# A change to a kernel

A Trainium2 kernel in Tile for eight cores. Each change is traced through the code before it is run; then its result is given, and at the end why.

## The inputs

From the reference program:

~~~python
kernel_name = 'mk_xattn_ffn_d1_seqx_r4_8b2873'
~~~

The reference program's inputs, by name, type and shape, before any split over the cores:

~~~text
x: bfloat16 [32, 128, 256]
ctx_768: bfloat16 [32, 128, 192]
L0_xattn_Wq: bfloat16 [256, 256]
L0_xattn_bq: bfloat16 [256]
L0_xattn_Wk: bfloat16 [192, 256]
L0_xattn_bk: bfloat16 [256]
L0_xattn_Wv: bfloat16 [192, 256]
L0_xattn_bv: bfloat16 [256]
L0_xattn_Wo: bfloat16 [256, 256]
L0_xattn_bo: bfloat16 [256]
L0_ffn_clip_x: bfloat16 [1]
L0_ffn_clip_down: bfloat16 [1]
L0_ffn_w_gate: bfloat16 [704, 256]
L0_ffn_w_up: bfloat16 [704, 256]
L0_ffn_w_down: bfloat16 [256, 704]
~~~

## The kernel

This version passes the check below.

~~~python
import numpy as np
from concourse.libnrt import get_dma_mask_from_physical, logical_to_physical_core_id
import concourse.tile as tile
from concourse import bass, mybir
F32 = mybir.dt.float32
BF16 = mybir.dt.bfloat16
I8 = mybir.dt.int8
AF = mybir.ActivationFunctionType
OP = mybir.AluOpType
AX = mybir.AxisListType
ET = mybir.EngineType
GROUPS = [list(range(8))]
B, T, C, CK, H, D, I = 4, 128, 256, 192, 16, 16, 704
NT = B * T
IR = I // 8
HR = C // 8
ITILES = [(t, 128) for t in range(5)] + [(5, 64)]
MAGIC = 12582912.0
EPS = 1e-5
def input_shard_spec():
    ax = ("core_a", "core_b", "hbm")
    return {
        "x": (ax, None, None),
        "ctx_768": (ax, None, None),
        "L0_ffn_w_gate": (ax, None),
        "L0_ffn_w_up": (ax, None),
        "L0_ffn_w_down": (ax, None),
    }
def kernel(tc, ins, outs):
    nc = tc.nc
    out = outs[0]
    from contextlib import ExitStack
    V, A, P, PE = nc.vector, nc.scalar, nc.gpsimd, nc.tensor
    with ExitStack() as es:
        cst = es.enter_context(tc.sbuf_pool(name="cst", bufs=1))
        sb = es.enter_context(tc.sbuf_pool(name="sb", bufs=1))
        wk = es.enter_context(tc.sbuf_pool(name="wk", bufs=3))
        es.enter_context(tc.manual_schedule(engines={ET.PE, ET.Activation, ET.DVE, ET.Pool, ET.SP}))
        xt = [cst.tile([128, 2, C], BF16, name=f"xt{h}") for h in range(2)]
        ct = [cst.tile([128, 2, CK], BF16, name=f"ct{h}") for h in range(2)]
        wq = cst.tile([128, 2, C], BF16, name="wq")
        bq = cst.tile([1, C], BF16, name="bq")
        wk_ = cst.tile([97, 2, C], BF16, name="wk_")
        wv_ = cst.tile([97, 2, C], BF16, name="wv_")
        wo = cst.tile([128, 2, C], BF16, name="wo")
        bo = cst.tile([128, C], BF16, name="bo")
        clips = cst.tile([1, 2], BF16, name="clips")
        wgu = cst.tile([IR, 2, C], BF16, name="wgu")
        wd = cst.tile([HR, I], BF16, name="wd")
        V.memset(bo[:], 0.0)
        A.dma_start(out=ct[0][:], in_=ins["ctx_768"][0:2].rearrange("b q c -> q b c"))
        nc.sync.dma_start(out=xt[0][:], in_=ins["x"][0:2].rearrange("b q c -> q b c"))
        A.dma_start(out=wk_[0:96, :, :], in_=ins["L0_xattn_Wk"].rearrange("(t p) n -> p t n", p=96))
        nc.sync.dma_start(out=wk_[96:97, 1, :], in_=ins["L0_xattn_bk"][None, :])
        nc.sync.dma_start(out=wq[:], in_=ins["L0_xattn_Wq"].rearrange("(t p) n -> p t n", p=128))
        nc.sync.dma_start(out=bq[:], in_=ins["L0_xattn_bq"][None, :])
        nc.sync.dma_start(out=wv_[0:96, :, :], in_=ins["L0_xattn_Wv"].rearrange("(t p) n -> p t n", p=96))
        nc.sync.dma_start(out=wv_[96:97, 1, :], in_=ins["L0_xattn_bv"][None, :])
        nc.sync.dma_start(out=ct[1][:], in_=ins["ctx_768"][2:4].rearrange("b q c -> q b c"))
        nc.sync.dma_start(out=xt[1][:], in_=ins["x"][2:4].rearrange("b q c -> q b c"))
        nc.sync.dma_start(out=wo[:], in_=ins["L0_xattn_Wo"].rearrange("(t p) n -> p t n", p=128))
        nc.sync.dma_start(out=bo[0:1, :], in_=ins["L0_xattn_bo"][None, :])
        A.preload_act_table_set("natural_log_exp_and_others")
        ident = cst.tile([128, 128], BF16, name="ident")
        identf = cst.tile([128, 128], F32, name="identf")
        mask = cst.tile([128, 2], F32, name="mask")
        warm = cst.tile([128, 512], BF16, name="warm")
        eps_t = cst.tile([128, 1], F32, name="eps_t")
        ones_b = cst.tile([1, 256], BF16, name="ones_b")
        ones_k = cst.tile([128, 128], BF16, name="ones_k")
        cT = sb.tile([97, 2, NT], BF16, name="cT")
        Va = sb.tile([128, B, H, D + 1], BF16, name="Va")
        P.memset(ident[:], 0.0)
        P.affine_select(ident[:], ident[:], [[-1, 128]], OP.not_equal, 1.0, 0, 1)
        V.memset(warm[:], 0.0)
        V.memset(cT[96:97, :, :], 1.0)
        V.memset(eps_t[:], EPS)
        V.memset(ones_b[:], 1.0)
        P.memset(ones_k[:], 1.0)
        V.tensor_reduce(
            mask[:], ident[:].rearrange("p (g a e) -> p a g e", g=4, a=2), AX.XY, OP.add
        )
        P.memset(Va[:, :, :, D : D + 1], 1.0)
        P.dma_start(out=wgu[:, 0, :], in_=ins["L0_ffn_w_gate"][:, :])
        P.dma_start(out=wgu[:, 1, :], in_=ins["L0_ffn_w_up"][:, :])
        P.dma_start(out=wd[:], in_=ins["L0_ffn_w_down"][:, :])
        P.dma_start(out=clips[:, 0:1], in_=ins["L0_ffn_clip_x"][None, :])
        P.dma_start(out=clips[:, 1:2], in_=ins["L0_ffn_clip_down"][None, :])
        P.tensor_copy(identf[:], ident[:])
        xn = sb.tile([128, B, C], BF16, name="xn")
        xnT = sb.tile([128, 2, NT], BF16, name="xnT")
        QT = sb.tile([128, 2, NT], BF16, name="QT")
        Km = sb.tile([128, 2, 2, NT], BF16, name="Km")
        st1 = sb.tile([128, B, 6], F32, name="st1")
        mv1 = sb.tile([128, B, 2], F32, name="mv1")
        rs1 = sb.tile([128, B], F32, name="rs1")
        qb = sb.tile([128, 2], F32, name="qb")
        kraw = sb.tile([128, 2, 2 * T], BF16, name="kraw")
        def rstd_of(rs, mv):
            A.activation(rs, mv, AF.Ln, bias=eps_t[:])
            A.activation(rs, rs, AF.Exp, scale=-0.5)
        x1 = sb.tile([128, B, C], F32, name="x1")
        xn2 = sb.tile([128, B, C], F32, name="xn2")
        amx = sb.tile([128, B + 1], F32, name="amx")
        wdq = sb.tile([HR, I], BF16, name="wdq")
        msg = sb.tile([128, 4, IR], BF16, name="msg")
        msgd = sb.tile([128, 6, HR], BF16, name="msgd")
        ev = sb.tile([128, 4, 8, IR], BF16, name="ev")
        evd = sb.tile([128, 8, 6, HR], BF16, name="evd")
        P.memset(msgd[:], 0.0)
        krow = cst.tile([1, 2, 128], F32, name="krow")
        xq = sb.tile([128, 2, NT], BF16, name="xq")
        xq8 = sb.tile([128, 2, NT], I8, name="xq8")
        xTs = sb.tile([128, 2, 2 * T], F32, name="xTs")
        hT = sb.tile([128, 6, NT], BF16, name="hT")
        amh = sb.tile([128, 2, 6], F32, name="amh")
        V.memset(amh[:], 0.0)
        V.memset(hT[64:128, 5, :], 0.0)
        psA = es.enter_context(tc.psum_pool(name="psA", bufs=1))
        if True:
            def ps(shape, dt, name, tag, bufs):
                return psA.tile(shape, dt, name=name, tag=tag, bufs=bufs)
            misc = lambda shape, dt, name: ps(shape, dt, name, "misc", 3)
            def warm_up(n, w, cols=512):
                for _ in range(n):
                    PE.matmul(w[:, 0:cols], lhsT=warm[:, 0:128], rhs=warm[:, 0:cols], start=True, stop=True)
            def ctx_T(h):
                p = misc([96, 2, 2 * T], BF16, "cps")
                for bb in range(2):
                    for kt in range(2):
                        PE.transpose(p[:, kt, bb * T : (bb + 1) * T], ct[h][:, bb, kt * 96 : (kt + 1) * 96], ident[:])
                A.copy(cT[0:96, :, h * 256 : (h + 1) * 256], p[:])
            def k_mm(h, p, t):
                hs = slice(h * 256, (h + 1) * 256)
                cs = slice(t * 128, (t + 1) * 128)
                PE.matmul(p, lhsT=wk_[0:96, 0, cs], rhs=cT[0:96, 0, hs], start=True, stop=False)
                PE.matmul(p, lhsT=wk_[:, 1, cs], rhs=cT[:, 1, hs], start=False, stop=True)
            def k_evac(h, p, t, par, act):
                o = Km[:, t, par, h * 256 : (h + 1) * 256]
                if act:
                    A.activation(o, p, AF.Copy, scale=mask[:, par : par + 1])
                else:
                    V.tensor_scalar(o, p, mask[:, par : par + 1], None, OP.mult)
            def v_mm(h):
                p = misc([128, 2, C], F32, "vps")
                for bb in range(2):
                    ts = slice((2 * h + bb) * T, (2 * h + bb + 1) * T)
                    PE.matmul(p[:, bb, :], lhsT=cT[0:96, 0, ts], rhs=wv_[0:96, 0, :], start=True, stop=False)
                    PE.matmul(p[:, bb, :], lhsT=cT[:, 1, ts], rhs=wv_[:, 1, :], start=False, stop=True)
                A.copy(Va[:, 2 * h : 2 * h + 2, :, 0:D], p[:].rearrange("p b (h d) -> p b h d", d=D))
            def ln1_stats(h, bb):
                V.bn_stats(st1[:, 2 * h + bb, :], xt[h][:, bb, :])
                V.bn_aggr(mv1[:, 2 * h + bb, :], st1[:, 2 * h + bb, :])
            def ln1_rstd(h):
                rstd_of(rs1[:, 2 * h : 2 * h + 2], mv1[:, 2 * h : 2 * h + 2, 1])
            def x_T(h, p, kt):
                for bb in range(2):
                    PE.transpose(p[:, bb * T : (bb + 1) * T], xn[:, 2 * h + bb, kt * 128 : (kt + 1) * 128], ident[:])
            def q_bias():
                p = ps([128, 2], F32, "qbp", "S", 3)
                for t in range(2):
                    PE.matmul(p[:, t : t + 1], lhsT=bq[:, t * 128 : (t + 1) * 128], rhs=ones_b[:, 0:1], start=True, stop=True)
                V.tensor_scalar(qb[:], p[:], 0.25, None, OP.mult)
            def q_mm(h, p, t):
                hs = slice(h * 256, (h + 1) * 256)
                cs = slice(t * 128, (t + 1) * 128)
                for kt in range(2):
                    PE.matmul(p, lhsT=wq[:, kt, cs], rhs=xnT[:, kt, hs], start=kt == 0, stop=kt == 1)
            U = {}
            def rows(u):
                b, r = divmod(u, 4)
                return slice(b * T, (b + 1) * T), slice(32 * r, 32 * r + 32)
            def scores(us, ut):
                mms = [[], []]
                for u in us:
                    U[u] = {"S": ps([128, 4, T], F32, "S", "S", 3)}
                for u in ut:
                    U[u]["ST"] = ps([128, 4, T], F32, "ST", "ST", 2)
                for t in range(2):
                    for u in us:
                        ts, rs_ = rows(u)
                        mms[t].append((U[u]["S"][:, 2 * t : 2 * t + 2, :], QT[rs_, t, ts], Km[rs_, t, :, ts], dict(start=True, stop=True)))
                    for j in (2 * t, 2 * t + 1):
                        for u in ut:
                            ts, rs_ = rows(u)
                            mms[t].append((
                                U[u]["ST"][:, j, :], Km[rs_, j // 2, j % 2, ts], QT[rs_, j // 2, ts],
                                dict(start=j == 0, stop=False, skip_group_check=True),
                            ))
                for o, l, r_, kw in mms[0] + mms[1]:
                    PE.matmul(o, lhsT=l, rhs=r_, **kw)
            def S_max(u):
                m = wk.tile([128, 4], BF16, name="m", bufs=4)
                V.tensor_reduce(m[:], U[u]["S"][:], AX.X, OP.max, negate=True)
                U[u]["m"] = m
            def m_mm(u):
                ST, m = U[u]["ST"], U[u]["m"]
                for j in range(4):
                    PE.matmul(
                        ST[:, j, :], lhsT=m[:, j : j + 1].to_broadcast([128, 128]), rhs=ident[:],
                        start=False, stop=True, skip_group_check=True,
                    )
            def exp(u):
                PT = wk.tile([128, 4, T], BF16, name="PT", bufs=4)
                A.activation(PT[:], U[u]["ST"][:], AF.Exp)
                U[u]["PT"] = PT
            O, X = {}, {}
            def PV(u):
                b, r = divmod(u, 4)
                if r == 0:
                    O[b] = misc([128, H, D + 1], F32, "O")
                for j in range(4):
                    h = 8 * (j // 2) + 2 * r + (j % 2)
                    PE.matmul(O[b][:, h, :], lhsT=U[u]["PT"][:, j, :], rhs=Va[:, b, h, :], start=True, stop=True)
            def c1_rec(b):
                rec = wk.tile([128, H, 1], F32, name="rec")
                V.reciprocal(rec[:], O[b][:, :, D : D + 1])
                X.setdefault(b, {})["rec"] = rec
            def c1_mul(b):
                On = wk.tile([128, H, D], BF16, name="On")
                V.tensor_tensor(On[:], O[b][:, :, 0:D], X[b]["rec"][:].to_broadcast([128, H, D]), OP.mult)
                X[b]["On"] = On
            def c2(b):
                p = misc([128, 2, T], BF16, "oT_ps")
                oT = wk.tile([128, 2, T], BF16, name="oT")
                On = X[b]["On"][:].rearrange("p h d -> p (h d)")
                for t in range(2):
                    PE.transpose(p[:, t, :], On[:, t * 128 : (t + 1) * 128], ident[:])
                A.copy(oT[:], p[:])
                X[b]["oT"] = oT
            def c3a(b):
                xp = misc([128, C], F32, "xp")
                PE.matmul(xp[:], lhsT=ident[:], rhs=xt[b // 2][:, b % 2, :], start=True, stop=False)
                PE.matmul(xp[:], lhsT=ones_k[:], rhs=bo[:], start=False, stop=False)
                X.setdefault(b, {})["xp"] = xp
            def c3b(b):
                for t in range(2):
                    PE.matmul(X[b]["xp"][:], lhsT=X[b]["oT"][:, t, :], rhs=wo[:, t, :], start=False, stop=t == 1)
            def c4_stats(b):
                X[b]["st"] = wk.tile([128, 6], F32, name="st2")
                V.bn_stats(X[b]["st"][:], X[b]["xp"][:])
            def c4_aggr(b):
                X[b]["mv"] = wk.tile([128, 2], F32, name="mv2")
                V.bn_aggr(X[b]["mv"][:], X[b]["st"][:])
            def c4_copy(b):
                A.copy(x1[:, b, :], X[b]["xp"][:])
            def c4_rstd(b):
                rs2 = wk.tile([128, 1], F32, name="rs2")
                rstd_of(rs2[:], X[b]["mv"][:, 1:2])
                X[b]["rs"] = rs2
            def c4_nb(b):
                nb2 = wk.tile([128, 1], F32, name="nb2")
                V.tensor_scalar(nb2[:], X[b]["mv"][:, 0:1], -1.0, X[b]["rs"][:], OP.mult, OP.mult)
                X[b]["nb"] = nb2
            def c4_xn2(b):
                P.tensor_scalar(xn2[:, b, :], x1[:, b, :], X[b]["rs"][:], X[b]["nb"][:], OP.mult, OP.add)
            def c4_max(b):
                V.tensor_reduce(amx[:, b : b + 1], xn2[:, b, :], AX.X, OP.max, apply_absolute_value=True)
            W = {}
            am = wk.tile([IR, 3], F32, name="am_w", bufs=1)
            sc = wk.tile([IR, 3], F32, name="sc_w", bufs=1)
            inv = wk.tile([IR, 3], F32, name="inv_w", bufs=1)
            V.memset(am[:], 1.0)
            def w_absmax_gu():
                V.tensor_reduce(am[:, 0:2], wgu[:], AX.X, OP.max, apply_absolute_value=True)
            def w_absmax_d():
                V.tensor_reduce(am[0:HR, 2:3], wd[:], AX.X, OP.max, apply_absolute_value=True)
            def w_scale():
                V.tensor_scalar(sc[:], am[:], 1.0 / 127.0, None, OP.mult)
            def w_inv():
                V.reciprocal(inv[:], sc[:])
            gq = sb.tile([IR, 2, C], BF16, name="gq")
            def w_quant():
                for g in range(2):
                    tmp = wk.tile([IR, C], F32, name="tmp_gu", bufs=2)
                    P.tensor_scalar(tmp[:], wgu[:, g, :], inv[:, g : g + 1], MAGIC, OP.mult, OP.add)
                    P.tensor_scalar(gq[:, g, :], tmp[:], -MAGIC, sc[:, g : g + 1], OP.add, OP.mult)
                tmp = wk.tile([HR, I], F32, name="tmp_d", bufs=1)
                P.tensor_scalar(tmp[:], wd[:], inv[0:HR, 2:3], MAGIC, OP.mult, OP.add)
                P.tensor_scalar(wdq[:], tmp[:], -MAGIC, sc[0:HR, 2:3], OP.add, OP.mult)
            def w_T():
                p = misc([128, 4, IR], BF16, "wps")
                for g in range(2):
                    for kt in range(2):
                        PE.transpose(p[:, 2 * g + kt, :], gq[:, g, kt * 128 : (kt + 1) * 128], ident[0:IR, 0:IR])
                A.copy(msg[:], p[:])
            def w_Td():
                p = misc([128, 6, HR], BF16, "wpd")
                for t, n in ITILES:
                    PE.transpose(p[0:n, t, :], wdq[:, t * 128 : t * 128 + n], ident[0:HR, 0:HR])
                A.copy(msgd[:, 0:5, :], p[:, 0:5, :])
                A.copy(msgd[0:64, 5, :], p[0:64, 5, :])
            def w_send():
                with tc.collective(replica_groups=GROUPS, shared_outs=[ev[:], evd[:]], sems=2) as cc:
                    r0, r1 = cc.sems
                    inc = cc.remote_dma_broadcast_einops(ev[:], msg[:], remote_sem=r0, repeat="R p g f -> S p g R f")
                    incd = cc.remote_dma_broadcast_einops(evd[:], msgd[:], remote_sem=r1, repeat="R p t f -> S p R t f")
                    cc.wait_inc(r0, inc, acquire=[ev[:]])
                    cc.wait_inc(r1, incd, acquire=[evd[:]])
            wps = ps([128, 512], F32, "warmp", "ST", 2)
            warm_up(6, wps)
            cp = [misc([96, 2 * T], BF16, "cps") for _ in range(2)]
            for kt in range(2):
                for bb in range(2):
                    PE.transpose(cp[kt][:, bb * T : (bb + 1) * T], ct[0][:, bb, kt * 96 : (kt + 1) * 96], ident[:])
            warm_up(1, wps)
            ln1_stats(0, 0)
            ln1_stats(0, 1)
            ln1_rstd(0)
            A.copy(cT[0:96, 0, 0:256], cp[0][:])
            V.tensor_copy(cT[0:96, 1, 0:256], cp[1][:])
            for bb in range(2):
                V.tensor_scalar(xn[:, bb, :], xt[0][:, bb, :], mv1[:, bb, 0:1], rs1[:, bb : bb + 1], OP.subtract, OP.mult)
            kp = [ps([128, 2 * T], F32, "kps", "S", 3) for _ in range(2)]
            k_mm(0, kp[0][:], 0)
            k_mm(0, kp[1][:], 1)
            for par in range(2):
                k_evac(0, kp[0][:], 0, par, True)
            xp_ = [misc([128, 2 * T], BF16, "xps") for _ in range(2)]
            x_T(0, xp_[0], 0)
            x_T(0, xp_[1], 1)
            V.tensor_copy(xnT[:, 0, 0:256], xp_[0][:])
            A.copy(xnT[:, 1, 0:256], xp_[1][:])
            qp = [misc([128, 2 * T], F32, "qps"), ps([128, 2 * T], F32, "qps2", "S", 3)]
            warm_up(1, wps)
            q_bias()
            for par in range(2):
                k_evac(0, kp[1][:], 1, par, False)
            for t in range(2):
                q_mm(0, qp[t][:], t)
            A.activation(QT[:, 0, 0:256], qp[0][:], AF.Identity, bias=qb[:, 0:1], scale=0.25)
            V.tensor_scalar(QT[:, 1, 0:256], qp[1][:], 0.25, qb[:, 1:2], OP.mult, OP.add)
            v_mm(0)
            def bn1(b):
                V.bn_stats(st1[:, b, :], xt[b // 2][:, b % 2, :])
            def ag1(b):
                V.bn_aggr(mv1[:, b, :], st1[:, b, :])
            def xn1(b):
                V.tensor_scalar(xn[:, b, :], xt[b // 2][:, b % 2, :], mv1[:, b, 0:1], rs1[:, b : b + 1], OP.subtract, OP.mult)
            kinv = cst.tile([1, 2], F32, name="kinv")
            def k0():
                A.activation(kinv[:], clips[:], AF.Exp, scale=-1.0)
            def k1():
                V.tensor_scalar(kinv[:], kinv[:], 127.0, 127.0, OP.mult, OP.add)
            def k2():
                V.reciprocal(kinv[:], kinv[:])
            def k3():
                V.tensor_copy(krow[:], kinv[:].unsqueeze(2).to_broadcast([1, 2, 128]))
            def run(tab, u):
                for f, *args in tab.get(u, []):
                    f(*args)
            def k_half1():
                p = misc([128, 2, 2 * T], F32, "kps1")
                for t in range(2):
                    k_mm(1, p[:, t, :], t)
                A.copy(kraw[:], p[:])
                for par in range(2):
                    P.tensor_scalar(Km[:, :, par, 256:512], kraw[:], mask[:, par : par + 1], None, OP.mult)
            def x_half1():
                p = misc([128, 2, 2 * T], BF16, "xps1")
                for kt in range(2):
                    x_T(1, p[:, kt, :], kt)
                A.copy(xnT[:, :, 256:512], p[:])
            def q_half1():
                p = misc([128, 2, 2 * T], F32, "qps1")
                for t in range(2):
                    q_mm(1, p[:, t, :], t)
                for t in range(2):
                    A.activation(QT[:, t, 256:512], p[:, t, :], AF.Identity, bias=qb[:, t : t + 1], scale=0.25)
            EARLY = {0: [(ctx_T, 1)]}
            LATE = {
                0: [(k_half1,), (bn1, 2), (bn1, 3), (ag1, 2), (ag1, 3), (ln1_rstd, 1)],
                1: [(xn1, 2), (xn1, 3), (x_half1,), (w_absmax_gu,)],
                2: [(q_half1,), (c1_rec, 0), (c1_mul, 0), (c2, 0), (c3a, 0), (w_scale,)],
                3: [(c3b, 0), (c4_copy, 0), (v_mm, 1), (w_absmax_d,), (w_scale,), (k0,), (w_inv,), (w_quant,)],
                4: [(c4_stats, 0), (c1_rec, 1), (c4_aggr, 0), (c1_mul, 1), (k1,), (c2, 1), (c3a, 1), (c4_rstd, 0)],
                5: [(c3b, 1), (c4_nb, 0), (c4_xn2, 0), (k2,), (c4_copy, 1), (w_T,), (k3,)],
                6: [(c1_rec, 2), (c4_stats, 1), (c1_mul, 2), (c4_aggr, 1), (c2, 2), (c3a, 2), (c4_rstd, 1), (w_Td,), (w_send,)],
                7: [(c3b, 2), (c4_nb, 1), (c4_xn2, 1), (c4_max, 0)],
            }
            scores((0, 1), (0, 1))
            for p in range(8):
                a_, b_ = 2 * p, 2 * p + 1
                S_max(a_)
                S_max(b_)
                if p:
                    PV(a_ - 2)
                    PV(a_ - 1)
                run(EARLY, p)
                scores((a_ + 2, b_ + 2) if p < 7 else (), (a_, b_) if p else ())
                m_mm(a_)
                exp(a_)
                m_mm(b_)
                exp(b_)
                run(LATE, p)
            PV(14)
            b = 3
            c3a(b)
            PV(15)
            xT = [ps([128, 2, 2 * T], F32, "xT", "ST", 2) for _ in range(2)]
            def xn2_T(b):
                for t in range(2):
                    PE.transpose(xT[b // 2][:, t, (b % 2) * T : (b % 2 + 1) * T], xn2[:, b, t * 128 : (t + 1) * 128], identf[:])
            def c4_xn2_act(b):
                A.activation(xn2[:, b, :], X[b]["xp"][:], AF.Identity, bias=X[b]["nb"][:], scale=X[b]["rs"][:])
            wps = ps([128, 512], F32, "warmp", "S", 3)
            c1_rec(b)
            c1_mul(b)
            c4_stats(2)
            c4_aggr(2)
            xn2_T(0)
            warm_up(2, wps)
            c2(b)
            c4_rstd(2)
            c4_copy(2)
            c4_nb(2)
            c4_xn2_act(2)
            warm_up(1, wps)
            c3b(b)
            warm_up(5, wps)
            xn2_T(1)
            c4_stats(b)
            c4_max(1)
            c4_aggr(b)
            mm = wk.tile([128, 2], F32, name="mm", bufs=1)
            c4_rstd(b)
            V.tensor_reduce(mm[:, 0:1], X[b]["xp"][:], AX.X, OP.max)
            V.tensor_reduce(mm[:, 1:2], X[b]["xp"][:], AX.X, OP.min)
            V.tensor_scalar(amx[:, 3:5], mm[:], X[b]["mv"][:, 0:1], X[b]["rs"][:], OP.subtract, OP.mult)
            c4_max(2)
            xn2_T(2)
            warm_up(5, wps)
            c4_nb(b)
        def max_send(am, nm, behind):
            mine = cst.tile([1, 1], F32, name="mine" + nm)
            every = cst.tile([1, 8], F32, name="every" + nm)
            a1 = cst.tile([128, 1], F32, name="a1" + nm)
            V.tensor_reduce(a1[:], am, AX.X, OP.max, apply_absolute_value=True)
            behind()
            p1 = ps([1, 128], F32, "p1", "S", 3)
            PE.transpose(p1[:], a1[:], identf[:])
            V.tensor_reduce(mine[:], p1[:], AX.X, OP.max)
            with tc.collective(replica_groups=GROUPS, shared_outs=[every[:]], sems=1) as cc:
                (recv,) = cc.sems
                inc = cc.remote_dma_broadcast_einops(every[:], mine[:], remote_sem=recv, repeat="R p f -> S p (R f)")
                cc.wait_inc(recv, inc, acquire=[every[:]])
            return every
        def max_scale(every, k, nm):
            p2 = ps([128, 8], F32, "p2", "S", 3)
            PE.matmul(p2[:], lhsT=k, rhs=every[:], start=True, stop=True)
            s = cst.tile([128, 1], F32, name="s" + nm)
            inv = cst.tile([128, 1], F32, name="inv" + nm)
            V.tensor_reduce(s[:], p2[:], AX.X, OP.max)
            V.reciprocal(inv[:], s[:])
            return s, inv
        def behind_x():
            c4_xn2_act(3)
            A.copy(xTs[:], xT[0][:])
            c4_copy(3)
            A.preload_act_table(AF.Silu)
        everyx = max_send(amx[:], "x", behind_x)
        xn2_T(3)
        warm_up(1, wps)
        sx, invx = max_scale(everyx, krow[:, 0, :], "x")
        warm_up(4, wps)
        V.tensor_scalar(xq8[:, :, 0:256], xTs[:], invx[:], None, OP.mult)
        V.tensor_copy(xq[:, :, 0:256], xq8[:, :, 0:256])
        A.activation(xq8[:, :, 256:512], xT[1][:], AF.Copy, scale=invx[:])
        A.copy(xq[:, :, 256:512], xq8[:, :, 256:512])
        hmin = wk.tile([128, NT], BF16, name="hmin", bufs=1)
        if True:
            def h_min(t, n):
                V.tensor_scalar(hmin[0:n, :], hT[0:n, t, :], 1.0, None, OP.mult, OP.min, accum_out=amh[0:n, 1, t : t + 1])
            for t, n in ITILES:
                G = ps([128, NT], F32, "G", *(("S", 3) if t < 3 else ("ST", 2) if t < 5 else ("S", 3)))
                Up = misc([128, NT], F32, "Up")
                isl = slice(t * 128, t * 128 + n)
                for g, Pt in ((0, G), (1, Up)):
                    for hs in (slice(0, 256), slice(256, 512)) if t == 0 else (slice(0, 512),):
                        for kt in range(2):
                            PE.matmul(
                                Pt[0:n, hs], lhsT=ev[:, 2 * g + kt, :, :].rearrange("p r f -> p (r f)")[:, isl],
                                rhs=xq[:, kt, hs], start=kt == 0, stop=kt == 1,
                            )
                sg = wk.tile([128, NT], F32, name="sg")
                A.activation(sg[0:n, :], G[0:n, :], AF.Silu, scale=sx[0:n, :])
                V.tensor_tensor_reduce(
                    hT[0:n, t, :], Up[0:n, :], sg[0:n, :], sx[0:n, :], -3.0e38, OP.mult, OP.max, accum_out=amh[0:n, 0, t : t + 1]
                )
                if t:
                    h_min(t - 1, 128)
            h_min(5, 64)
        ot = sb.tile([128, B, C], BF16, name="ot")
        every = sb.tile([128, 8, B, C], BF16, name="every")
        hq8 = sb.tile([128, 6, NT], I8, name="hq8")
        hq = sb.tile([128, 6, NT], BF16, name="hq")
        if True:
            wps = ps([128, 512], F32, "warmp", "S", 3)
            warm_up(7, wps)
            everyh = max_send(amh[:].rearrange("p a t -> p (a t)"), "h", lambda: None)
            warm_up(3, wps)
            sh, invh = max_scale(everyh, krow[:, 1, :], "h")
            warm_up(6, wps)
            yps = []
            for b in range(B):
                ts = slice(b * T, (b + 1) * T)
                V.tensor_scalar(hq8[:, :, ts], hT[:, :, ts], invh[:], None, OP.mult)
                A.copy(hq[:, 0:4, ts], hq8[:, 0:4, ts])
                P.tensor_copy(hq[:, 4:6, ts], hq8[:, 4:6, ts])
                yp = ps([128, C], F32, "yp", *(("misc", 3) if b < 3 else ("ST", 2)))
                for t, n in ITILES:
                    PE.matmul(yp[:], lhsT=hq[0:n, t, ts], rhs=evd[0:n, :, t, :], start=t == 0, stop=t == 5)
                yps.append(yp)
            for b in range(B):
                V.scalar_tensor_tensor(ot[:, b, :], yps[b][:], sh[:], x1[:, b, :], OP.mult, OP.add)
            out_b = out.rearrange("(r b) q c -> b q r c", b=B)
            with tc.collective(replica_groups=GROUPS, shared_outs=[every[:]], sems=B) as cc:
                for arm in tc.SwitchCoreId([ET.Pool, ET.SP, ET.Activation], n=128):
                    r = arm.logical % 8
                    phys = [logical_to_physical_core_id(arm.logical - r + k, arm.node_id_4) for k in range(8)]
                    masks = [get_dma_mask_from_physical(p, phys[0]) for p in phys]
                    if r == 0:
                        cc.wait_entry_barrier(synchronizes=[])
                    for b in range(B):
                        if r:
                            cc.remote_dma(
                                every[:, r, b, :], ot[:, b, :], remote_sem=cc.sems[b],
                                pid=phys[0] % 8, routing_id=arm.pa.rid, dma_engine_mask=masks[r],
                            )
                        else:
                            inc = sum(bin(m).count("1") for m in masks[1:])
                            cc.wait_inc(cc.sems[b], inc, acquire=[every[:, :, b, :]])
                            A.dma_start(out=out[b], in_=ot[:, b, :])
                            nc.sync.dma_start(out=out_b[b][:, 1:8, :], in_=every[:, 1:8, b, :])
~~~

## The check

Each version is built for the chip and then run in the instruction-level simulator with its race detector on. The run must end, and the outputs must be finite and agree with the reference within bounds. A version can fail by a data race, a semaphore race, a deadlock, NaN or inf, wrong values, a read of memory that it has not written, or a refusal by the build. The simulator fills memory that was never written with NaN and refuses most reads of bytes that still belong to an earlier tile. Tile gives a tile its slot at its first write; tiles of one tag take their slots in the order in which the code first writes them, while other ready work may be reordered; a deadlock over slots is found when the kernel is built.

## Change 1, to the kernel above

~~~diff
--- before.py
+++ after.py
@@ -50,6 +50,7 @@
         V.memset(bo[:], 0.0)
         A.dma_start(out=ct[0][:], in_=ins["ctx_768"][0:2].rearrange("b q c -> q b c"))
         nc.sync.dma_start(out=xt[0][:], in_=ins["x"][0:2].rearrange("b q c -> q b c"))
+        nc.sync.dma_start(out=xt[1][:], in_=ins["x"][2:4].rearrange("b q c -> q b c"))
         A.dma_start(out=wk_[0:96, :, :], in_=ins["L0_xattn_Wk"].rearrange("(t p) n -> p t n", p=96))
         nc.sync.dma_start(out=wk_[96:97, 1, :], in_=ins["L0_xattn_bk"][None, :])
         nc.sync.dma_start(out=wq[:], in_=ins["L0_xattn_Wq"].rearrange("(t p) n -> p t n", p=128))
@@ -57,7 +58,6 @@
         nc.sync.dma_start(out=wv_[0:96, :, :], in_=ins["L0_xattn_Wv"].rearrange("(t p) n -> p t n", p=96))
         nc.sync.dma_start(out=wv_[96:97, 1, :], in_=ins["L0_xattn_bv"][None, :])
         nc.sync.dma_start(out=ct[1][:], in_=ins["ctx_768"][2:4].rearrange("b q c -> q b c"))
-        nc.sync.dma_start(out=xt[1][:], in_=ins["x"][2:4].rearrange("b q c -> q b c"))
         nc.sync.dma_start(out=wo[:], in_=ins["L0_xattn_Wo"].rearrange("(t p) n -> p t n", p=128))
         nc.sync.dma_start(out=bo[0:1, :], in_=ins["L0_xattn_bo"][None, :])
         A.preload_act_table_set("natural_log_exp_and_others")
@@ -120,7 +120,7 @@
         if True:
             def ps(shape, dt, name, tag, bufs):
                 return psA.tile(shape, dt, name=name, tag=tag, bufs=bufs)
-            misc = lambda shape, dt, name: ps(shape, dt, name, "misc", 3)
+            misc = lambda shape, dt, name: ps(shape, dt, name, "misc", 2)
             def warm_up(n, w, cols=512):
                 for _ in range(n):
                     PE.matmul(w[:, 0:cols], lhsT=warm[:, 0:128], rhs=warm[:, 0:cols], start=True, stop=True)
@@ -208,7 +208,7 @@
             def PV(u):
                 b, r = divmod(u, 4)
                 if r == 0:
-                    O[b] = misc([128, H, D + 1], F32, "O")
+                    O[b] = ps([128, H, D + 1], F32, "O", "O", 1)
                 for j in range(4):
                     h = 8 * (j // 2) + 2 * r + (j % 2)
                     PE.matmul(O[b][:, h, :], lhsT=U[u]["PT"][:, j, :], rhs=Va[:, b, h, :], start=True, stop=True)
@@ -221,7 +221,7 @@
                 V.tensor_tensor(On[:], O[b][:, :, 0:D], X[b]["rec"][:].to_broadcast([128, H, D]), OP.mult)
                 X[b]["On"] = On
             def c2(b):
-                p = misc([128, 2, T], BF16, "oT_ps")
+                p = ps([128, 2, T], BF16, "oT_ps", *(("misc", 2) if b < 3 else ("S", 3)))
                 oT = wk.tile([128, 2, T], BF16, name="oT")
                 On = X[b]["On"][:].rearrange("p h d -> p (h d)")
                 for t in range(2):
@@ -297,6 +297,12 @@
                     incd = cc.remote_dma_broadcast_einops(evd[:], msgd[:], remote_sem=r1, repeat="R p t f -> S p R t f")
                     cc.wait_inc(r0, inc, acquire=[ev[:]])
                     cc.wait_inc(r1, incd, acquire=[evd[:]])
+            def bn1(b):
+                V.bn_stats(st1[:, b, :], xt[b // 2][:, b % 2, :])
+            def ag1(b):
+                V.bn_aggr(mv1[:, b, :], st1[:, b, :])
+            def xn1(b):
+                V.tensor_scalar(xn[:, b, :], xt[b // 2][:, b % 2, :], mv1[:, b, 0:1], rs1[:, b : b + 1], OP.subtract, OP.mult)
             wps = ps([128, 512], F32, "warmp", "ST", 2)
             warm_up(6, wps)
             cp = [misc([96, 2 * T], BF16, "cps") for _ in range(2)]
@@ -307,36 +313,37 @@
             ln1_stats(0, 0)
             ln1_stats(0, 1)
             ln1_rstd(0)
+            bn1(2)
             A.copy(cT[0:96, 0, 0:256], cp[0][:])
             V.tensor_copy(cT[0:96, 1, 0:256], cp[1][:])
-            for bb in range(2):
-                V.tensor_scalar(xn[:, bb, :], xt[0][:, bb, :], mv1[:, bb, 0:1], rs1[:, bb : bb + 1], OP.subtract, OP.mult)
+            xn1(0)
+            xn1(1)
+            bn1(3)
             kp = [ps([128, 2 * T], F32, "kps", "S", 3) for _ in range(2)]
             k_mm(0, kp[0][:], 0)
-            k_mm(0, kp[1][:], 1)
-            for par in range(2):
-                k_evac(0, kp[0][:], 0, par, True)
             xp_ = [misc([128, 2 * T], BF16, "xps") for _ in range(2)]
             x_T(0, xp_[0], 0)
             x_T(0, xp_[1], 1)
+            k_mm(0, kp[1][:], 1)
+            warm_up(1, wps)
+            q_bias()
+            k_evac(0, kp[0][:], 0, 0, True)
             V.tensor_copy(xnT[:, 0, 0:256], xp_[0][:])
             A.copy(xnT[:, 1, 0:256], xp_[1][:])
-            qp = [misc([128, 2 * T], F32, "qps"), ps([128, 2 * T], F32, "qps2", "S", 3)]
-            warm_up(1, wps)
-            q_bias()
-            for par in range(2):
-                k_evac(0, kp[1][:], 1, par, False)
+            k_evac(0, kp[0][:], 0, 1, True)
+            k_evac(0, kp[1][:], 1, 0, False)
+            ag1(2)
+            ag1(3)
+            k_evac(0, kp[1][:], 1, 1, False)
+            qp = [misc([128, 2 * T], F32, "qps"), ps([128, 2 * T], F32, "qps2", "O", 1)]
             for t in range(2):
                 q_mm(0, qp[t][:], t)
             A.activation(QT[:, 0, 0:256], qp[0][:], AF.Identity, bias=qb[:, 0:1], scale=0.25)
             V.tensor_scalar(QT[:, 1, 0:256], qp[1][:], 0.25, qb[:, 1:2], OP.mult, OP.add)
+            ln1_rstd(1)
+            xn1(2)
+            xn1(3)
             v_mm(0)
-            def bn1(b):
-                V.bn_stats(st1[:, b, :], xt[b // 2][:, b % 2, :])
-            def ag1(b):
-                V.bn_aggr(mv1[:, b, :], st1[:, b, :])
-            def xn1(b):
-                V.tensor_scalar(xn[:, b, :], xt[b // 2][:, b % 2, :], mv1[:, b, 0:1], rs1[:, b : b + 1], OP.subtract, OP.mult)
             kinv = cst.tile([1, 2], F32, name="kinv")
             def k0():
                 A.activation(kinv[:], clips[:], AF.Exp, scale=-1.0)
@@ -367,15 +374,15 @@
                     q_mm(1, p[:, t, :], t)
                 for t in range(2):
                     A.activation(QT[:, t, 256:512], p[:, t, :], AF.Identity, bias=qb[:, t : t + 1], scale=0.25)
-            EARLY = {0: [(ctx_T, 1)]}
+            EARLY = {0: [(ctx_T, 1), (x_half1,)]}
             LATE = {
-                0: [(k_half1,), (bn1, 2), (bn1, 3), (ag1, 2), (ag1, 3), (ln1_rstd, 1)],
-                1: [(xn1, 2), (xn1, 3), (x_half1,), (w_absmax_gu,)],
-                2: [(q_half1,), (c1_rec, 0), (c1_mul, 0), (c2, 0), (c3a, 0), (w_scale,)],
-                3: [(c3b, 0), (c4_copy, 0), (v_mm, 1), (w_absmax_d,), (w_scale,), (k0,), (w_inv,), (w_quant,)],
-                4: [(c4_stats, 0), (c1_rec, 1), (c4_aggr, 0), (c1_mul, 1), (k1,), (c2, 1), (c3a, 1), (c4_rstd, 0)],
-                5: [(c3b, 1), (c4_nb, 0), (c4_xn2, 0), (k2,), (c4_copy, 1), (w_T,), (k3,)],
-                6: [(c1_rec, 2), (c4_stats, 1), (c1_mul, 2), (c4_aggr, 1), (c2, 2), (c3a, 2), (c4_rstd, 1), (w_Td,), (w_send,)],
+                0: [(k_half1,), (q_half1,), (w_absmax_gu,)],
+                1: [(w_absmax_d,), (w_scale,), (v_mm, 1), (k0,)],
+                2: [(c1_rec, 0), (w_inv,), (c1_mul, 0), (k1,), (c2, 0), (c3a, 0), (w_quant,)],
+                3: [(c3b, 0), (k2,)],
+                4: [(c1_rec, 1), (c4_stats, 0), (c1_mul, 1), (c4_copy, 0), (c4_aggr, 0), (c2, 1), (c3a, 1), (c4_rstd, 0), (k3,)],
+                5: [(c3b, 1), (c4_nb, 0), (c4_xn2, 0), (w_T,)],
+                6: [(c1_rec, 2), (c4_stats, 1), (c1_mul, 2), (c4_copy, 1), (c4_aggr, 1), (w_Td,), (w_send,), (c2, 2), (c3a, 2), (c4_rstd, 1)],
                 7: [(c3b, 2), (c4_nb, 1), (c4_xn2, 1), (c4_max, 0)],
             }
             scores((0, 1), (0, 1))
@@ -473,7 +480,7 @@
                 V.tensor_scalar(hmin[0:n, :], hT[0:n, t, :], 1.0, None, OP.mult, OP.min, accum_out=amh[0:n, 1, t : t + 1])
             for t, n in ITILES:
                 G = ps([128, NT], F32, "G", *(("S", 3) if t < 3 else ("ST", 2) if t < 5 else ("S", 3)))
-                Up = misc([128, NT], F32, "Up")
+                Up = ps([128, NT], F32, "Up", *(("misc", 2) if t % 3 < 2 else ("O", 1)))
                 isl = slice(t * 128, t * 128 + n)
                 for g, Pt in ((0, G), (1, Up)):
                     for hs in (slice(0, 256), slice(256, 512)) if t == 0 else (slice(0, 512),):
@@ -507,7 +514,7 @@
                 V.tensor_scalar(hq8[:, :, ts], hT[:, :, ts], invh[:], None, OP.mult)
                 A.copy(hq[:, 0:4, ts], hq8[:, 0:4, ts])
                 P.tensor_copy(hq[:, 4:6, ts], hq8[:, 4:6, ts])
-                yp = ps([128, C], F32, "yp", *(("misc", 3) if b < 3 else ("ST", 2)))
+                yp = ps([128, C], F32, "yp", *(("misc", 2) if b < 2 else ("O", 1) if b == 2 else ("ST", 2)))
                 for t, n in ITILES:
                     PE.matmul(yp[:], lhsT=hq[0:n, t, ts], rhs=evd[0:n, :, t, :], start=t == 0, stop=t == 5)
                 yps.append(yp)
~~~

### Trace

1. The diff in order:
   - The `xt[1]` load moves to second place on the SP queue.
   - `misc` falls from 3 slots to 2.
   - `O[b]` gets a new PSUM tag `"O"` with 1 slot.
   - `c2` uses `misc` for b < 3 and `"S"` for b = 3.
   - `bn1`, `ag1`, `xn1` are defined earlier. The prologue is reordered, `qps2` goes to `"O"`, and layer-norm work for half 1 joins the prologue.
   - `EARLY`/`LATE` are rearranged: `x_half1` goes to EARLY 0, `q_half1` to LATE 0, the weight and `k0..k3` steps move earlier, `w_send` goes before `c2(2)`.
   - `Up` uses `misc`, `misc`, `O` in turn; `yp` uses `misc`, `misc`, `O`, `ST`.

2. Banks. Before: 3 + 3 + 2 = 8. Now `misc` 2, `O` 1, `S` 3, `ST` 2 = 8. The Trainium skill's PSUM page gives 8 banks of 2 KiB per partition. The largest tiles, such as `[128, 2, C]` F32 and `[128, NT]` F32, take 2048 bytes. `O` takes 16·17·4 = 1088 bytes. No use of `misc` with 3 remains: the lambda and `yp` both say 2. Every `"O"` use says 1. The space fits exactly.

3. Prologue, `misc` order: cp0, cp1, xps0, xps1, qps, vps. With `manual_schedule` naming all five engines, each engine is taken in code order; a cycle would need a slot freed only by a later instruction.
   - xps0/xps1 need `A.copy(cT[0:96, 0, ...], cp[0])` and the V copy of `cp[1]`; both are printed before `x_T`.
   - qps needs xps0 or xps1 free; both copies to `xnT` come before `q_mm`.
   - vps needs the other; also before.

   `S` holds kps, kps, qbp: three slots. `S0` and `S1` then wait for the evacuations of `kp` or the `qb` scaling, all earlier in code. `qps2` is the first tile of `O`.

4. Does the reordered prologue make a cross-engine cycle? V: stats of 0 and 1, `bn1(2)` (waits only for the `xt[1]` DMA, which waits for nothing), the cT copy, `xn1(0)`, `xn1(1)`, `bn1(3)`. ACT: `ln1_rstd(0)` before its cT copy. PE: `k_mm` on kp0 needs cT, `x_T` needs `xn`, then kp1, `q_bias`. V's `q_bias` scaling and xnT copy come after those. `QT` waits on `q_mm`, and `q_mm` on both xnT copies. ACT's `ln1_rstd(1)` needs `ag1(2)` and `ag1(3)`, which V issues before its `QT` write. `xn1(2)` follows `ln1_rstd(1)`. Every edge points backwards in code order.

5. Are the half-1 values written before they are read? `bn1(2)`/`bn1(3)` write `st1`, `ag1` writes `mv1`, `ln1_rstd(1)` writes `rs1[:, 2:4]`, `xn1` writes `xn[:, 2:4]`. `x_half1` then writes `xnT[:, :, 256:512]` in EARLY 0, and `q_half1` in LATE 0 reads it. `ctx_T(1)` writes cT before `k_half1`. Scores of unit 8 (batch 2) are issued at p = 3, well after Km and QT half 1 at p = 0. `v_mm(1)` at p = 1 writes `Va[:, 2:4]`, first used by `PV(8)` at p = 5. Values in place.

6. `misc` in the loop with 2 slots:
   - p = 0: cps takes the slot freed by ACT's QT write or the Va copy, xps1 the other. kps1 and qps1 follow the ACT copies to cT and xnT.
   - p = 1: vps(1), after the kraw copy.
   - p = 2: oT(0) after the QT writes, xp(0) after the Va copy; both ACT instructions are earlier.
   - p = 4: xp(0) is still held when `c2(1)` starts. oT(1) takes oT(0)'s slot. xp(1) in `c3a(1)` needs xp(0) or oT(1) freed. The readers of xp(0), `c4_stats(0)` and `c4_copy(0)`, both precede `c2(1)` in the list; the oT copy is also earlier.
   - p = 5: xp(1) is held; wps takes the other slot.
   - p = 6: `c4_stats(1)` and `c4_copy(1)` release xp(1) before `w_Td`. wpd, oT(2), xp(2) are three tiles in two slots, and each takes a slot freed by an ACT copy already issued.

   No later instruction is needed to free a slot.

7. Tail: xp(2) stays live through `c4_xn2_act(2)`. `c3a(3)` then takes the slot oT(2) left. Would `c2(3)` have a slot in `misc`? It would not: xp(2)'s last reader comes after `c2(3)`. The diff sends that tile to `"S"`: `*(("misc", 2) if b < 3 else ("S", 3))`. `S` there holds `warmp` (live to `warm_up(4, wps)`), plus oT(3), then p1 and p2. S14 and S15 were released by `S_max`. Two or three live tiles fit in three slots. That line closes the doubt.

8. `O` with one slot: `PV(4)` at p = 3 writes O[1] and needs O[0] released. `PV(3)` ran at p = 2, and `c1_rec(0)`, `c1_mul(0)` are in LATE 2, so V's readers precede. Same for O[2] at p = 5 (LATE 4) and O[3] at p = 7 (LATE 6). O[0] needs qps2, read by V's `QT[:, 1, 0:256]`. Each `PV` matmul is a group of its own with `start=True, stop=True`; clearing bank bits does not clear data, so the heads do not disturb each other.

9. Feed-forward tiles: Up0 and Up1 take the slots of xp(2) and xp(3), whose last readers (`behind_x` and the `mm` reductions) were issued before. Up2 takes O[3]'s slot, freed by `c1_mul(3)`. Up3 and Up4 follow V's reductions of Up0 and Up1; Up5 follows Up2. yp0 and yp1 need Up3 and Up4, yp2 needs Up5, yp3 needs a `G` in `ST`; all read before. The four yp tiles sit in 2 + 1 + 1 slots until the final adds.

10. Weight chain: `w_absmax_gu` in LATE 0; `w_absmax_d` and `w_scale` in LATE 1; `w_inv` and `w_quant` in LATE 2. The dropped earlier `w_scale` would have been overwritten; the remaining one sees all three columns of `am`. `k0`, `k1`, `k2`, `k3` at p = 1, 2, 3, 4 keep order. `krow` is first read in `max_scale`.

11. Epilogue of attention: `c4_copy(0)` writes x1 at p = 4, before `c4_xn2(0)` at p = 5. `c4_copy(1)` at p = 6 is before `c4_xn2(1)` at p = 7. `c4_rstd` follows `c4_aggr`, and `c4_nb` follows `c4_rstd`, in each case. Pool has only SBUF operands here, so the rule that GpSimd cannot reach PSUM holds.

12. Does moving `w_send` before `c2(2)` allow a wait across cores? Which engine the collective waits on is not printed. Its sends read only msg and msgd, whose writers `w_T` and `w_Td` come earlier on every core. So no core's send depends on another's receipt, whichever engine holds the wait. `ev` and `evd` have no other writer and are read only after the acquire.

13. DMA order: the moved load writes `xt[1]` once, with nothing earlier touching it, and Tile orders its readers after it. No new operand form appears.

14. Weighing: no fault was found. The riskiest access is the first write of `oT_ps` for b = 3, with both `misc` slots held by xp(2) and xp(3); its `"S"` tag closes it. Next is xp(1) at p = 4, closed by `c4_copy(0)` standing before `c2(1)`. The remaining doubt is in the unseen collective expansion. The forecast is a pass.

Verdict before the run: it passes the check (chance of passing: 88 in 100).

### Result

The version passed the check.

## Why change 1 passed

A near version deadlocked:

~~~text
concourse.bass_interp.DeadlockException: Deadlock detected!
Tile oT_ps_741 (needed by I-743, InstMatmult from kernel.py::228) is waiting for a slot of tag 'misc' of pool 'psA' (bufs=2); all of that tag's slots are held by xp_668, xp_719.
If the tiles on a line above must be live at the same time, raise bufs= for their tag or give some of them another tag.
Core 0, ins I-744, InstMatmult from kernel.py::228 deadlocked waiting for instruction I-743, InstMatmult from kernel.py::228 to start in instruction I-744
Core 0, ins I-745, InstTensorCopy from kernel.py::229 deadlocked waiting for instruction I-744, InstMatmult from kernel.py::228 to complete in instruction I-745
[cut]
~~~

From that version to this one:

~~~diff
--- before.py
+++ after.py
@@ -222,5 +222,5 @@
                 X[b]["On"] = On
             def c2(b):
-                p = misc([128, 2, T], BF16, "oT_ps")
+                p = ps([128, 2, T], BF16, "oT_ps", *(("misc", 2) if b < 3 else ("S", 3)))
                 oT = wk.tile([128, 2, T], BF16, name="oT")
                 On = X[b]["On"][:].rearrange("p h d -> p (h d)")
~~~

The likeliest break was `c2(3)` in the tail, where the change leaves `misc` two slots. `xp(2)` is still unread by `c4_copy(2)` and `c4_xn2_act(2)`, both printed after `c2(b)`, and `c3a(b)` has put `xp(3)` in the other slot. With `oT_ps` in `misc`, its transposes cannot start. The ACT copy inside `c2` waits for them, and `c4_copy(2)` stands behind that copy on ACT. `xp(3)` cannot free its slot either, because `c3b(b)` needs `oT`.

The near version differs in that one line. Its message says `oT_ps_741` waits for a `misc` slot (bufs=2) held by `xp_668` and `xp_719`, likely `xp(2)` and `xp(3)`. I-745, the copy, waits on the transpose I-744.

The passing line sends b = 3 to `("S", 3)`. There all `S_max` reads are issued earlier, so `warmp` and `oT_ps` both find slots, and `p2` can take the slot that the `oT` copy frees.

In the kernel before the change, `misc` had 3 slots, the third held by `O[3]`, which `c1_mul(3)` frees before `c2(3)`.

The deciding rule comes from the check's text, the message and the kernel's `manual_schedule`: a tile takes its slot at its first write, and, where each engine is taken in code order, a slot must not wait on an instruction queued behind the waiter.

On a chip. No chip run of this version is shown, and a pass in the simulator leaves that open.

The trace in hindsight. Step 7 decided it: it found both `misc` slots held by `xp(2)` and `xp(3)` at `c2(3)` and named the `"S"` line that the near version lacks.

Step 9 is false in "whose last readers (`behind_x` and the `mm` reductions)". `xp(2)` is last read by `c4_xn2_act(2)`. The `mm` reductions read `xp(3)`, whose last readers are `c4_xn2_act(3)` and `c4_copy(3)` in `behind_x`. All are issued before `Up0`, so the slots are free as the step claims.

Step 12 rested on the unseen expansion of the collective. The `cc.wait_inc` there only declares a count and holds no engine, and the pass agrees in the simulator.

To carry over. When a change cuts the slots of a shared PSUM tag, check at each first write in the tail which tiles still hold slots, and whether their last readers stand behind an instruction that waits for the new tile.
